# A change to a kernel

A Trainium2 kernel in raw Bass. Each change is traced through the code before it is run; then its result is given, and at the end why.

## The inputs

The reference program's inputs, by name, type and shape:

~~~text
dense_ctx: float32 [2048, 16]
ids: int32 [2048, 32]
tbl_0: float32 [12500, 64]
tbl_1: float32 [1000, 64]
tbl_2: float32 [12500, 64]
tbl_3: float32 [1250, 64]
tbl_4: float32 [1250, 64]
tbl_5: float32 [12500, 64]
tbl_6: float32 [12500, 64]
tbl_7: float32 [12500, 64]
tbl_8: float32 [1250, 64]
tbl_9: float32 [1000, 64]
tbl_10: float32 [12500, 64]
tbl_11: float32 [12500, 64]
tbl_12: float32 [1000, 64]
tbl_13: float32 [1250, 64]
tbl_14: float32 [125000, 64]
tbl_15: float32 [12500, 64]
tbl_16: float32 [12500, 64]
tbl_17: float32 [1250, 64]
tbl_18: float32 [12500, 64]
tbl_19: float32 [1250, 64]
tbl_20: float32 [1000, 64]
tbl_21: float32 [125000, 64]
tbl_22: float32 [1000, 64]
tbl_23: float32 [12500, 64]
tbl_24: float32 [1250, 64]
tbl_25: float32 [1000, 64]
tbl_26: float32 [12500, 64]
tbl_27: float32 [1000, 64]
tbl_28: float32 [1250, 64]
tbl_29: float32 [12500, 64]
tbl_30: float32 [12500, 64]
tbl_31: float32 [12500, 64]
W_top1: float32 [272, 512]
b_top1: float32 [512]
W_top2: float32 [512, 256]
b_top2: float32 [256]
W_top3: float32 [256, 1]
L0_rec_kernel: float32 [64, 496, 64]
L0_rec_W: float32 [256, 496]
L0_rec_b: float32 [256]
~~~

## The kernel

This version passes the check below.

~~~python
from contextlib import ExitStack
import concourse.bass as bass
from concourse import mybir
NUM_FIELDS = 32
EMB = 64
BATCH = 2048
DENSE = 16
D1 = 256
H1 = 512
H2 = 256
P = 128
COLS = 512
DOUBLES = NUM_FIELDS // 2
CHUNK_TILES = (1, 3, 4, 4, 4)
CHUNKS = [(sum(CHUNK_TILES[:i]), tiles) for i, tiles in enumerate(CHUNK_TILES)]
NCHUNKS = len(CHUNKS)
assert sum(CHUNK_TILES) * P == BATCH
SLOTS = []
for _m in range(1, DOUBLES):
    SLOTS += [(_m, _j) for _j in range(_m)]
    if _m % 4 == 3:
        SLOTS += [(_m - 2, None), (_m, None)]
NSLOTS = len(SLOTS)
FIRST_SLOT = {m: SLOTS.index((m, 0)) for m in range(1, DOUBLES)}
SLOT_BLOCK = []
BLOCKS = []
for _m, _j in SLOTS:
    SLOT_BLOCK.append(len(BLOCKS))
    BLOCKS += [(_m, None, 0)] if _j is None else [(_m, _j, 0), (_m, _j, 1)]
NBLOCKS = len(BLOCKS)
NQUADS = NBLOCKS // 4
assert NBLOCKS == 248
GROUP_QUADS = 32
HALVES = 2
QUARTER = 32
NGROUPS = -(-NQUADS // GROUP_QUADS)
PHASE = 2
NPHASES = NSLOTS // PHASE
TURN_EVERY = 2
RING = 3
SUM_LAG = 2
PROD_BLOCKS = 16
PROD_QUADS = PROD_BLOCKS // 4
TURNS_AHEAD = 4
SPARE_AT = NQUADS - (NGROUPS - 1) * GROUP_QUADS
SPARE = 32 - SPARE_AT
assert HALVES * 4 * SPARE == DENSE
NSUMS = NGROUPS * HALVES
LAYER_TERMS = [NSUMS] * 4 + [4] * 2 + [2]
NOUTS = len(LAYER_TERMS)
H1_OUTS, H2_OUTS = 4, 6
FIRST_LAYER_PHASE = 4
K_PIECES = [(1, 3), (4, 5), (6, 7), (8, 9), (10, 11), (12, 13), (14, 14), (15, 15)]
def row_slots(m):
    return [s for s, (row, j) in enumerate(SLOTS) if row == m and j is not None]
def piece_range(piece):
    first, last = K_PIECES[piece]
    start = FIRST_SLOT[first]
    end = FIRST_SLOT[last + 1] if last + 1 < DOUBLES else NSLOTS
    return start, end
def piece_of(s):
    return next(n for n in range(len(K_PIECES)) if piece_range(n)[0] <= s < piece_range(n)[1])
def last_slot_of_double(j):
    return max(s for s, (m, p) in enumerate(SLOTS) if j in (m, p) or (p is None and j == m - 1))
LAST_SLOT = [last_slot_of_double(j) for j in range(DOUBLES)]
def pair_index(r, c):
    return r * NUM_FIELDS - r * (r + 1) // 2 + c - r - 1
def block_pairs(n):
    m, j, half = BLOCKS[n]
    if j is None:
        return (2 * m, 2 * m + 1), (2 * m - 2, 2 * m - 1)
    return (2 * j, 2 * m + half), (2 * j + 1, 2 * m + half)
def sum_rows():
    rows = [0] * (NSUMS * P)
    for n in range(NBLOCKS):
        quad = n // 4
        for half, pair in enumerate(block_pairs(n)):
            rows[(quad // GROUP_QUADS * HALVES + half) * P + n % 4 * 32 + quad % GROUP_QUADS] = pair_index(*pair)
    return rows
def quads_done(phase):
    if phase < 0:
        return 0
    if phase >= NPHASES - 1:
        return NQUADS
    return SLOT_BLOCK[(phase + 1) * PHASE] // 4
def program():
    steps = [("fold", 0, 0)]
    steps += [("turn", 0, j) for j in range(TURNS_AHEAD)]
    for i in range(NCHUNKS):
        for phase in range(NPHASES):
            steps += [("slot", i, s) for s in range(phase * PHASE, (phase + 1) * PHASE)]
            if i == 0:
                turned = [j for j in range(TURNS_AHEAD, DOUBLES) if FIRST_SLOT[j] // PHASE - 1 == phase]
            else:
                turn = TURNS_AHEAD + phase // TURN_EVERY
                turned = [turn] if phase % TURN_EVERY == TURN_EVERY - 1 and turn < DOUBLES else []
            steps += [("turn", i, j) for j in turned]
            turn = (phase - NPHASES) // TURN_EVERY + TURNS_AHEAD
            if i + 1 < NCHUNKS and phase % TURN_EVERY == TURN_EVERY - 1 and turn >= 0:
                steps.append(("turn", i + 1, turn))
            if phase < SUM_LAG and i > 0:
                late = range(quads_done(NPHASES - 1 + phase - SUM_LAG), quads_done(NPHASES + phase - SUM_LAG))
                steps += [("sum", i - 1, q) for q in late]
            done = range(quads_done(phase - SUM_LAG - 1), quads_done(phase - SUM_LAG))
            steps += [("sum", i, q) for q in done]
            k = (phase - FIRST_LAYER_PHASE) // TURN_EVERY
            if i > 0 and phase % TURN_EVERY == TURN_EVERY - 1 and 0 <= k < NOUTS:
                steps.append(("layer", i - 1, k))
    steps += [("sum", NCHUNKS - 1, q) for q in range(quads_done(NPHASES - 1 - SUM_LAG), NQUADS)]
    steps += [("layer", NCHUNKS - 1, k) for k in range(NOUTS)]
    return steps
PROGRAM = program()
RING_USES = [step for step in PROGRAM if step[0] in ("slot", "turn", "layer")]
RING_USE = {step: n for n, step in enumerate(RING_USES)}
TURN_USE = {step[1:]: n for n, step in enumerate(step for step in PROGRAM if step[0] == "turn")}
def ring_bank(kind, i, which):
    return 2 * (RING_USE[kind, i, which] % RING)
def wait(engine, semaphore, count):
    if count > 0:
        engine.wait_ge(semaphore, count)
def build(nc, tables, ids, dense_t, k_slots, w_cols, l0_b, w_top1, b_top1, w_top2, b_top2, w_top3, out):
    fp32 = mybir.dt.float32
    i32 = mybir.dt.int32
    u32 = mybir.dt.uint32
    ALU = mybir.AluOpType
    ACT = mybir.ActivationFunctionType
    with ExitStack() as ctx:
        def sb(name, shape, dt=fp32):
            return ctx.enter_context(nc.sbuf_tensor(name, shape, dt))
        def psum(name, shape):
            return ctx.enter_context(nc.psum_tensor(name, shape, fp32))
        def sem(name):
            return ctx.enter_context(nc.semaphore(name))
        k_sb = sb("k_sb", [P, NSLOTS, P])
        emb = sb("emb", [P, DOUBLES, 4, 2, EMB])
        emb_t = sb("emb_t", [P, DOUBLES, COLS])
        prod = sb("prod", [P, PROD_BLOCKS, COLS])
        ids_sb = sb("ids_sb", [P, BATCH // P, NUM_FIELDS], i32)
        ident = sb("ident", [P, P])
        row_sel = sb("row_sel", [P, 63])
        w_comb_sb = sb("w_comb_sb", [P, NSUMS, H1])
        b_comb_sb = sb("b_comb_sb", [P, H1 // P])
        w2_sb = sb("w2_sb", [P, H1 // P, H2])
        w3_sb = sb("w3_sb", [P, H2 // P])
        l0_b_sb = sb("l0_b_sb", [P, D1 // P])
        b1_sb = sb("b1_sb", [P, H1 // P])
        b2_sb = sb("b2_sb", [P, H2 // P])
        sums_sb = sb("sums_sb", [P, NSUMS, COLS])
        h1_sb = sb("h1_sb", [P, H1 // P, COLS])
        h2_sb = sb("h2_sb", [P, H2 // P, COLS])
        y_sb = sb("y_sb", [1, BATCH])
        w_cols_sb, w1_sb = h1_sb[:, 0:D1 // P, :], h1_sb[:, D1 // P:, :]
        bilinear = psum("bilinear", [P, 2 * RING, COLS])
        sums = psum("sums", [P, HALVES, COLS])
        s_ids = [sem(f"s_ids{n}") for n in range(2)]
        s_k = [sem(f"s_k{n}") for n in range(len(K_PIECES))]
        s_factors = sem("s_factors")
        s_weights = sem("s_weights")
        s_consts = sem("s_consts")
        s_ident = sem("s_ident")
        s_folded = sem("s_folded")
        s_folded_out = sem("s_folded_out")
        s_gathered = [sem(f"s_gathered{j}") for j in range(DOUBLES)]
        s_turned = sem("s_turned")
        s_emb_t = sem("s_emb_t")
        s_bilinear = sem("s_bilinear")
        s_prod = sem("s_prod")
        s_summed = sem("s_summed")
        s_sums_out = sem("s_sums_out")
        s_dense = sem("s_dense")
        s_layer = sem("s_layer")
        s_layer_out = sem("s_layer_out")
        s_stored = sem("s_stored")
        def cols(i):
            return CHUNKS[i][1] * P
        def gathered_count(i):
            return 32 * (CHUNKS[i][0] + CHUNKS[i][1])
        block = ctx.enter_context(nc.Block())
        @block.sync
        def _(sp):
            ids_by_tile = ids.rearrange("(t p) f -> p t f", p=P)
            first = CHUNK_TILES[0]
            sp.dma_start(ids_sb[:, 0:first, :], ids_by_tile[:, 0:first, :]).then_inc(s_ids[0], 16)
            for piece in range(len(K_PIECES)):
                start, end = piece_range(piece)
                sp.dma_start(k_sb[:, start:end, :], k_slots[:, start:end, :]).then_inc(s_k[piece], 16)
                if piece == 0:
                    sp.dma_start(ids_sb[:, first:, :], ids_by_tile[:, first:, :]).then_inc(s_ids[1], 16)
            for i in range(NCHUNKS):
                at = CHUNKS[i][0] * P
                sp.wait_ge(s_sums_out, (i + 1) * NSUMS)
                for b in range(8):
                    row = 32 * (b % 4) + SPARE_AT
                    sp.dma_start(sums_sb[row:row + SPARE, NSUMS - HALVES + b // 4, 0:cols(i)],
                                 dense_t[b * SPARE:(b + 1) * SPARE, at:at + cols(i)]).then_inc(s_dense, 16)
            sp.wait_ge(s_layer_out, NCHUNKS * NOUTS)
            sp.dma_start(out, y_sb[:]).then_inc(s_stored, 16)
            sp.wait_ge(s_stored, 16)
        @block.gpsimd
        def _(pool):
            pool.wait_ge(s_ids[0], 16)
            for i, (start, tiles) in enumerate(CHUNKS):
                if i == 1:
                    pool.wait_ge(s_consts, 1)
                    pool.wait_ge(s_ids[1], 16)
                for j in range(DOUBLES):
                    if i > 0:
                        pool.wait_ge(s_turned, TURN_USE[i - 1, j] + 1)
                    for f in (2 * j, 2 * j + 1):
                        for t in range(tiles):
                            nc.gpsimd.indirect_dma_start(
                                emb[:, j, t, f % 2, :], None, tables[f],
                                bass.IndirectOffsetOnAxis(ap=ids_sb[:, start + t, f:f + 1].bitcast(u32), axis=0),
                            ).then_inc(s_gathered[j], 16)
                    if i == 0 and j == 0:
                        pool.wait_ge(s_consts, 1)
                        nc.gpsimd.affine_select(out=ident[:], in_=ident[:], compare_op=ALU.not_equal, fill=1.0,
                                                base=0, pattern=[[-1, P]], channel_multiplier=1).then_inc(s_ident, 1)
        @block.scalar
        def _(act):
            factors = (
                (w_cols_sb, w_cols.rearrange("(k p) n -> p k n", p=P)),
                (w1_sb, w_top1[0:D1, :].rearrange("(k p) n -> p k n", p=P)),
                (l0_b_sb[:], l0_b),
                (b1_sb[:], b_top1),
            )
            for dst, src in factors:
                act.dma_start(dst, src).then_inc(s_factors, 16)
            weights = [
                (w2_sb[:], w_top2.rearrange("(g p) n -> p g n", p=P)),
                (w3_sb[:], w_top3),
                (b2_sb[:], b_top2),
            ]
            for b in range(8):
                row = 32 * (b % 4) + SPARE_AT
                weights.append((w_comb_sb[row:row + SPARE, NSUMS - HALVES + b // 4, :],
                                w_top1[D1 + b * SPARE:D1 + (b + 1) * SPARE, :]))
            for dst, src in weights:
                act.dma_start(dst, src).then_inc(s_weights, 16)
            def turn_out(i, j):
                act.wait_ge(s_turned, TURN_USE[i, j] + 1)
                if i > 0:
                    act.wait_ge(s_prod, (i - 1) * NSLOTS + LAST_SLOT[j] + 1)
                nc.scalar.activation(emb_t[:, j, 0:cols(i)], bilinear[:, ring_bank("turn", i, j), 0:cols(i)],
                                     ACT.Copy).then_inc(s_emb_t, 1)
            def group_out(i, g):
                act.wait_ge(s_summed, i * NQUADS + min(GROUP_QUADS * (g + 1), NQUADS))
                wait(act, s_layer, (i - 1) * NOUTS + H1_OUTS)
                for half in range(HALVES):
                    nc.scalar.activation(sums_sb[:, g * HALVES + half, 0:cols(i)], sums[:, half, 0:cols(i)],
                                         ACT.Copy).then_inc(s_sums_out, 1)
            def layer_out(i, k):
                n = cols(i)
                source = bilinear[:, ring_bank("layer", i, k), 0:n]
                act.wait_ge(s_layer, i * NOUTS + k + 1)
                if k < H1_OUTS:
                    nc.scalar.activation(h1_sb[:, k, 0:n], source, ACT.Relu,
                                         bias=b_comb_sb[:, k:k + 1]).then_inc(s_layer_out, 1)
                elif k < H2_OUTS:
                    m = k - H1_OUTS
                    nc.scalar.activation(h2_sb[:, m, 0:n], source, ACT.Relu,
                                         bias=b2_sb[:, m:m + 1]).then_inc(s_layer_out, 1)
                else:
                    at = CHUNKS[i][0] * P
                    nc.scalar.activation(y_sb[:, at:at + n], source[0:1, :], ACT.Copy).then_inc(s_layer_out, 1)
            for kind, i, which in PROGRAM:
                if kind == "turn":
                    turn_out(i, which)
                elif kind == "sum" and ((which + 1) % GROUP_QUADS == 0 or which == NQUADS - 1):
                    group_out(i, which // GROUP_QUADS)
                elif kind == "layer":
                    layer_out(i, which)
        @block.vector
        def _(dve):
            nc.vector.memset(ident[:], 0.0).then_inc(s_consts, 1)
            nc.vector.memset(row_sel[:], 0.0).then_inc(s_consts, 1)
            dve.wait_ge(s_consts, 2)
            nc.vector.memset(row_sel[:, 31:32], 1.0).then_inc(s_consts, 1)
            dve.wait_ge(s_factors, 16 * 4)
            dve.wait_ge(s_folded, 1)
            nc.vector.tensor_tensor(b_comb_sb[:], bilinear[:, NSUMS, 0:H1 // P], b1_sb[:], ALU.add).then_inc(s_folded_out, 1)
            for at, g in enumerate(reversed(range(NSUMS))):
                dve.wait_ge(s_folded, at + 2)
                if g >= NSUMS - HALVES:
                    parts_out = [slice(32 * b, 32 * b + SPARE_AT) for b in range(4)]
                else:
                    parts_out = [slice(0, P)]
                for rows in parts_out:
                    last = nc.vector.tensor_copy(w_comb_sb[rows, g, :], bilinear[rows, g, :])
                last.then_inc(s_folded_out, 1)
            def multiply(i, s):
                m, j = SLOTS[s]
                n = cols(i)
                g = i * NSLOTS + s
                bank = ring_bank("slot", i, s)
                quad = i * NQUADS + SLOT_BLOCK[s] // 4
                at = (i * NBLOCKS + SLOT_BLOCK[s]) % PROD_BLOCKS
                wait(dve, s_summed, quad - PROD_QUADS + 1)
                dve.wait_ge(s_bilinear, g + 1)
                if j is None:
                    nc.vector.tensor_tensor(prod[EMB:P, at, 0:n], bilinear[EMB:P, bank, 0:n],
                                            emb_t[EMB:P, m - 1, 0:n], ALU.mult)
                    last = nc.vector.tensor_tensor(prod[0:EMB, at, 0:n], bilinear[0:EMB, bank + 1, 0:n],
                                                   emb_t[0:EMB, m, 0:n], ALU.mult)
                else:
                    last = nc.vector.tensor_tensor(prod[:, at:at + 2, 0:n], bilinear[:, bank:bank + 2, 0:n],
                                                   emb_t[:, j:j + 1, 0:n].to_broadcast([P, 2, n]), ALU.mult)
                last.then_inc(s_prod, 1)
            for kind, i, which in PROGRAM:
                if kind == "slot":
                    multiply(i, which)
        @block.tensor
        def _(pe):
            def fold():
                pe.wait_ge(s_factors, 16 * 4)
                for m in range(H1 // P):
                    for k in range(D1 // P):
                        last = nc.tensor.matmul(bilinear[:, NSUMS, m:m + 1], w1_sb[:, k, m * P:(m + 1) * P],
                                                l0_b_sb[:, k:k + 1], start=k == 0, stop=k == D1 // P - 1)
                last.then_inc(s_folded, 1)
                for g in reversed(range(NSUMS)):
                    for k in range(D1 // P):
                        last = nc.tensor.matmul(bilinear[:, g, :], w_cols_sb[:, k, g * P:(g + 1) * P], w1_sb[:, k, :],
                                                start=k == 0, stop=k == D1 // P - 1)
                    last.then_inc(s_folded, 1)
                pe.wait_ge(s_consts, 3)
                pe.wait_ge(s_ident, 1)
                pe.wait_ge(s_folded_out, 1 + NSUMS)
            def ring_free(kind, i, which):
                use = RING_USE[kind, i, which] - RING
                if use < 0:
                    return
                kind, i, which = RING_USES[use]
                if kind == "slot":
                    pe.wait_ge(s_prod, i * NSLOTS + which + 1)
                elif kind == "turn":
                    pe.wait_ge(s_emb_t, TURN_USE[i, which] + 1)
                else:
                    pe.wait_ge(s_layer_out, i * NOUTS + which + 1)
            def turn(i, j):
                ring_free("turn", i, j)
                pe.wait_ge(s_gathered[j], gathered_count(i))
                for t in range(CHUNKS[i][1]):
                    last = nc.tensor.transpose(bilinear[:, ring_bank("turn", i, j), t * P:(t + 1) * P],
                                               emb[:, j, t, :, :], ident[:])
                last.then_inc(s_turned, 1)
            def slot(i, s):
                m, j = SLOTS[s]
                n = cols(i)
                bank = ring_bank("slot", i, s)
                if i == 0 and (s == 0 or piece_of(s) != piece_of(s - 1)):
                    pe.wait_ge(s_k[piece_of(s)], 16)
                if j == 0:
                    pe.wait_ge(s_emb_t, TURN_USE[i, m] + 1)
                ring_free("slot", i, s)
                low = m if j is not None else m - 1
                for row, double in ((0, low), (EMB, m)):
                    for col in range(0, P, QUARTER):
                        last = nc.tensor.matmul(bilinear[col:col + QUARTER, bank + row // EMB, 0:n],
                                                k_sb[row:row + EMB, s, col:col + QUARTER],
                                                emb_t[row:row + EMB, double, 0:n], start=True, stop=True,
                                                tile_position=(row, col))
                last.then_inc(s_bilinear, 1)
            def slot_of_block(n):
                return max(s for s in range(NSLOTS) if SLOT_BLOCK[s] <= n)
            def sum_quad(i, quad):
                n = cols(i)
                group, pos = divmod(quad, GROUP_QUADS)
                if pos == 0:
                    wait(pe, s_sums_out, i * NSUMS + group * HALVES)
                pe.wait_ge(s_prod, i * NSLOTS + slot_of_block(4 * quad + 3) + 1)
                at = (i * NBLOCKS + 4 * quad) % PROD_BLOCKS
                for half in range(HALVES):
                    rows = slice(half * EMB, (half + 1) * EMB)
                    for b in range(4):
                        last = nc.tensor.matmul(sums[32 * b:32 * b + 32, half, 0:n], row_sel[rows, 31 - pos:63 - pos],
                                                prod[rows, at + b, 0:n], start=pos == 0,
                                                stop=pos == GROUP_QUADS - 1 or quad == NQUADS - 1,
                                                tile_position=(half * EMB, 32 * b))
                last.then_inc(s_summed, 1)
            def layer(i, k):
                n = cols(i)
                if i == 0 and k == 0:
                    pe.wait_ge(s_weights, 16 * 11)
                ring_free("layer", i, k)
                if k < H1_OUTS:
                    pe.wait_ge(s_sums_out, (i + 1) * NSUMS)
                elif k < H2_OUTS:
                    pe.wait_ge(s_layer_out, i * NOUTS + H1_OUTS)
                else:
                    pe.wait_ge(s_layer_out, i * NOUTS + H2_OUTS)
                for term in range(LAYER_TERMS[k]):
                    if k < H1_OUTS:
                        if term == NSUMS - HALVES:
                            pe.wait_ge(s_dense, (i + 1) * (16 * 8))
                        weights, x = w_comb_sb[:, term, k * P:(k + 1) * P], sums_sb[:, term, 0:n]
                    elif k < H2_OUTS:
                        weights, x = w2_sb[:, term, (k - H1_OUTS) * P:(k - H1_OUTS + 1) * P], h1_sb[:, term, 0:n]
                    else:
                        weights, x = w3_sb[:, term:term + 1], h2_sb[:, term, 0:n]
                    last = nc.tensor.matmul(bilinear[0:weights.shape[1], ring_bank("layer", i, k), 0:n], weights, x,
                                            start=term == 0, stop=term == LAYER_TERMS[k] - 1)
                last.then_inc(s_layer, 1)
            for kind, i, which in PROGRAM:
                if kind == "fold":
                    fold()
                elif kind == "turn":
                    turn(i, which)
                elif kind == "slot":
                    slot(i, which)
                elif kind == "sum":
                    sum_quad(i, which)
                elif kind == "layer":
                    layer(i, which)
def kernel(**inputs):
    import numpy as np
    import concourse.bacc as bacc
    from concourse.bass_utils import run_bass_kernel_spmd
    nc = bacc.Bacc("TRN2", target_bir_lowering=False, num_devices=1)
    arrays = {}
    def give(name, a):
        a = np.ascontiguousarray(a)
        arrays[name] = a
        return nc.dram_tensor(name, a.shape, mybir.dt.from_np(a.dtype), kind="ExternalInput").ap()
    def columns(v):
        return np.asarray(v).reshape(-1, P).T
    tables = [give(f"table_{f}", inputs[f"tbl_{f}"]) for f in range(NUM_FIELDS)]
    ids = give("ids", inputs["ids"])
    dense_t = give("dense_t", np.asarray(inputs["dense_ctx"]).T)
    k = np.asarray(inputs["L0_rec_kernel"])
    operands = np.zeros((2, EMB, NSLOTS, 2, EMB), k.dtype)
    for s, (m, j) in enumerate(SLOTS):
        if j is None:
            operands[0, :, s, 1] = k[:, pair_index(2 * m - 2, 2 * m - 1), :].T
            operands[1, :, s, 0] = k[:, pair_index(2 * m, 2 * m + 1), :]
        else:
            for half in range(2):
                for r in range(2):
                    operands[half, :, s, r] = k[:, pair_index(2 * j + r, 2 * m + half), :]
    k_slots = give("k_slots", operands.reshape(P, NSLOTS, P))
    w_cols = give("w_cols", np.asarray(inputs["L0_rec_W"])[:, sum_rows()])
    l0_b = give("l0_b", columns(inputs["L0_rec_b"]))
    w_top1 = give("w_top1", inputs["W_top1"])
    b_top1 = give("b_top1", columns(inputs["b_top1"]))
    w_top2 = give("w_top2", inputs["W_top2"])
    b_top2 = give("b_top2", columns(inputs["b_top2"]))
    w_top3 = give("w_top3", columns(inputs["W_top3"]))
    out = nc.dram_tensor("out", (1, BATCH), mybir.dt.float32, kind="ExternalOutput").ap()
    build(nc, tables, ids, dense_t, k_slots, w_cols, l0_b, w_top1, b_top1, w_top2, b_top2, w_top3, out)
    r = run_bass_kernel_spmd(nc, [arrays], core_ids=[0])
    return np.asarray(r.results[0]["out"]).reshape(BATCH, 1)
~~~

## The check

Each version is built for the chip and then run in the instruction-level simulator with its race detector on. The run must end, and the outputs must be finite and agree with the reference within bounds. A version can fail by a data race, a semaphore race, a deadlock, NaN or inf, wrong values, a read of memory that it has not written, or a refusal by the build. The simulator fills memory that was never written with NaN and refuses most reads of bytes that still belong to an earlier tile. The race detector takes semaphore waits and drains, with what follows from them, as order. Queue order serves between TensorE's matmuls and transposes, except in the row-tile case below; on another engine it does not order a compute instruction's write after an earlier compute instruction's read, whatever the distance. It also counts as data races, when nothing orders them, two engines on one PSUM bank and 32-partition quadrant, reads included; two matmuls from different row tiles of one tiling mode into one bank and quadrant; and two Pool instructions in which different Q7 cores both read or both write the same 16 partitions, the cores being counted from each operand's start partition. A wait on an engine's compute instruction covers its earlier compute instructions. Most reads of SBUF or PSUM bytes last written under another tensor's name are refused, padding included.

## Change 1, to the kernel above

~~~diff
--- before.py
+++ after.py
@@ -15,13 +15,19 @@
 CHUNKS = [(sum(CHUNK_TILES[:i]), tiles) for i, tiles in enumerate(CHUNK_TILES)]
 NCHUNKS = len(CHUNKS)
 assert sum(CHUNK_TILES) * P == BATCH
-SLOTS = []
+BATCHED_FIELDS = 8
+BATCHED_DOUBLES = BATCHED_FIELDS // 2
+FIRST_BATCHED = 8
+BATCHED = BATCHED_FIELDS * 2 * (DOUBLES - FIRST_BATCHED)
+OPERANDS = []
 for _m in range(1, DOUBLES):
-    SLOTS += [(_m, _j) for _j in range(_m)]
+    OPERANDS += [(_m, _j) for _j in range(_m)]
     if _m % 4 == 3:
-        SLOTS += [(_m - 2, None), (_m, None)]
+        OPERANDS += [(_m - 2, None), (_m, None)]
+NOPERANDS = len(OPERANDS)
+FIRST_OPERAND = {m: OPERANDS.index((m, 0)) for m in range(1, DOUBLES)}
+SLOTS = [(m, j) for m, j in OPERANDS if m < FIRST_BATCHED or j is None or j >= BATCHED_DOUBLES]
 NSLOTS = len(SLOTS)
-FIRST_SLOT = {m: SLOTS.index((m, 0)) for m in range(1, DOUBLES)}
 SLOT_BLOCK = []
 BLOCKS = []
 for _m, _j in SLOTS:
@@ -29,37 +35,40 @@
     BLOCKS += [(_m, None, 0)] if _j is None else [(_m, _j, 0), (_m, _j, 1)]
 NBLOCKS = len(BLOCKS)
 NQUADS = NBLOCKS // 4
-assert NBLOCKS == 248
+assert NBLOCKS % 4 == 0 and 2 * NBLOCKS + BATCHED == 496
 GROUP_QUADS = 32
 HALVES = 2
 QUARTER = 32
 NGROUPS = -(-NQUADS // GROUP_QUADS)
-PHASE = 2
-NPHASES = NSLOTS // PHASE
-TURN_EVERY = 2
 RING = 3
-SUM_LAG = 2
-PROD_BLOCKS = 16
+SUM_LAG = 4
+PROD_BLOCKS = 12
 PROD_QUADS = PROD_BLOCKS // 4
+BATCH_PRODS = 3
 TURNS_AHEAD = 4
-SPARE_AT = NQUADS - (NGROUPS - 1) * GROUP_QUADS
+TURN_EVERY = 4
+FIRST_LAYER = 8
+LAYER_EVERY = 4
+FIRST_BATCH_AFTER = 20
+LAST_BATCH_BEFORE = 10
+REDUCE_LAG = 2
+BATCHED_AT = NQUADS - (NGROUPS - 1) * GROUP_QUADS
+BATCHED_ROWS = BATCHED // (HALVES * 4)
+SPARE_AT = BATCHED_AT + BATCHED_ROWS
 SPARE = 32 - SPARE_AT
-assert HALVES * 4 * SPARE == DENSE
+assert HALVES * 4 * SPARE == DENSE and BATCHED_ROWS % BATCHED_FIELDS == 0
 NSUMS = NGROUPS * HALVES
 LAYER_TERMS = [NSUMS] * 4 + [4] * 2 + [2]
 NOUTS = len(LAYER_TERMS)
 H1_OUTS, H2_OUTS = 4, 6
-FIRST_LAYER_PHASE = 4
 K_PIECES = [(1, 3), (4, 5), (6, 7), (8, 9), (10, 11), (12, 13), (14, 14), (15, 15)]
-def row_slots(m):
-    return [s for s, (row, j) in enumerate(SLOTS) if row == m and j is not None]
 def piece_range(piece):
     first, last = K_PIECES[piece]
-    start = FIRST_SLOT[first]
-    end = FIRST_SLOT[last + 1] if last + 1 < DOUBLES else NSLOTS
+    start = FIRST_OPERAND[first]
+    end = FIRST_OPERAND[last + 1] if last + 1 < DOUBLES else NOPERANDS
     return start, end
-def piece_of(s):
-    return next(n for n in range(len(K_PIECES)) if piece_range(n)[0] <= s < piece_range(n)[1])
+def piece_of_row(m):
+    return next(n for n, (first, last) in enumerate(K_PIECES) if first <= m <= last)
 def last_slot_of_double(j):
     return max(s for s, (m, p) in enumerate(SLOTS) if j in (m, p) or (p is None and j == m - 1))
 LAST_SLOT = [last_slot_of_double(j) for j in range(DOUBLES)]
@@ -70,49 +79,80 @@
     if j is None:
         return (2 * m, 2 * m + 1), (2 * m - 2, 2 * m - 1)
     return (2 * j, 2 * m + half), (2 * j + 1, 2 * m + half)
+def batched_row(m, c):
+    half, n = divmod(((m - FIRST_BATCHED) * 2 + c) * BATCHED_FIELDS, 4 * BATCHED_ROWS)
+    return half, n // BATCHED_ROWS * 32 + BATCHED_AT + n % BATCHED_ROWS
 def sum_rows():
     rows = [0] * (NSUMS * P)
     for n in range(NBLOCKS):
         quad = n // 4
         for half, pair in enumerate(block_pairs(n)):
             rows[(quad // GROUP_QUADS * HALVES + half) * P + n % 4 * 32 + quad % GROUP_QUADS] = pair_index(*pair)
+    for m in range(FIRST_BATCHED, DOUBLES):
+        for c in range(2):
+            half, row = batched_row(m, c)
+            for r in range(BATCHED_FIELDS):
+                rows[(NSUMS - HALVES + half) * P + row + r] = pair_index(r, 2 * m + c)
     return rows
-def quads_done(phase):
-    if phase < 0:
-        return 0
-    if phase >= NPHASES - 1:
-        return NQUADS
-    return SLOT_BLOCK[(phase + 1) * PHASE] // 4
+def units(i):
+    tiles = CHUNKS[i][1]
+    batches = [(m, t) for m in range(FIRST_BATCHED, DOUBLES) for t in range(tiles)]
+    after = SLOTS.index((FIRST_BATCHED, BATCHED_DOUBLES)) if i == 0 else FIRST_BATCH_AFTER
+    order, done = [], 0
+    for s in range(NSLOTS):
+        order.append(("slot", i, s))
+        while done < len(batches) and after + done * (NSLOTS - LAST_BATCH_BEFORE - after) / len(batches) <= s:
+            order.append(("batch", i, batches[done]))
+            done += 1
+    order += [("batch", i, b) for b in batches[done:]]
+    return order
+def row_of(unit):
+    kind, i, which = unit
+    return SLOTS[which][0] if kind == "slot" else which[0]
+UNITS = [units(i) for i in range(NCHUNKS)]
+ALL_UNITS = [unit for order in UNITS for unit in order]
+FIRST_OF_ROW = [{m: next(u for u in order if row_of(u) == m) for m in range(1, DOUBLES)} for order in UNITS]
+def last_slot_of_quad(quad):
+    return max(s for s in range(NSLOTS) if SLOT_BLOCK[s] <= 4 * quad + 3)
 def program():
     steps = [("fold", 0, 0)]
     steps += [("turn", 0, j) for j in range(TURNS_AHEAD)]
-    for i in range(NCHUNKS):
-        for phase in range(NPHASES):
-            steps += [("slot", i, s) for s in range(phase * PHASE, (phase + 1) * PHASE)]
-            if i == 0:
-                turned = [j for j in range(TURNS_AHEAD, DOUBLES) if FIRST_SLOT[j] // PHASE - 1 == phase]
-            else:
-                turn = TURNS_AHEAD + phase // TURN_EVERY
-                turned = [turn] if phase % TURN_EVERY == TURN_EVERY - 1 and turn < DOUBLES else []
-            steps += [("turn", i, j) for j in turned]
-            turn = (phase - NPHASES) // TURN_EVERY + TURNS_AHEAD
-            if i + 1 < NCHUNKS and phase % TURN_EVERY == TURN_EVERY - 1 and turn >= 0:
+    sums, reduces = [], []
+    for at, (kind, i, which) in enumerate(ALL_UNITS):
+        steps.append((kind, i, which))
+        if kind == "slot":
+            quads = [q for q in range(NQUADS) if last_slot_of_quad(q) == which]
+            sums += [(at + SUM_LAG, ("sum", i, q)) for q in quads]
+            if which == NSLOTS - 1:
+                sums.append((at + SUM_LAG + 1, ("join", i, 0)))
+            if i > 0 and which % TURN_EVERY == TURN_EVERY - 1 and TURNS_AHEAD + which // TURN_EVERY < DOUBLES:
+                steps.append(("turn", i, TURNS_AHEAD + which // TURN_EVERY))
+            turn = (which - NSLOTS) // TURN_EVERY + TURNS_AHEAD
+            if i + 1 < NCHUNKS and which % TURN_EVERY == TURN_EVERY - 1 and turn >= 0:
                 steps.append(("turn", i + 1, turn))
-            if phase < SUM_LAG and i > 0:
-                late = range(quads_done(NPHASES - 1 + phase - SUM_LAG), quads_done(NPHASES + phase - SUM_LAG))
-                steps += [("sum", i - 1, q) for q in late]
-            done = range(quads_done(phase - SUM_LAG - 1), quads_done(phase - SUM_LAG))
-            steps += [("sum", i, q) for q in done]
-            k = (phase - FIRST_LAYER_PHASE) // TURN_EVERY
-            if i > 0 and phase % TURN_EVERY == TURN_EVERY - 1 and 0 <= k < NOUTS:
+            k = (which - FIRST_LAYER) // LAYER_EVERY
+            if i > 0 and which % LAYER_EVERY == LAYER_EVERY - 1 and 0 <= k < NOUTS:
                 steps.append(("layer", i - 1, k))
-    steps += [("sum", NCHUNKS - 1, q) for q in range(quads_done(NPHASES - 1 - SUM_LAG), NQUADS)]
+        else:
+            reduces += [(at + REDUCE_LAG * (half + 1), ("reduce", i, (*which, half))) for half in range(HALVES)]
+        if i == 0:
+            ahead = ALL_UNITS[at + 1:at + 4]
+            steps += [("turn", 0, row_of(u)) for u in ahead[-1:] if u[1] == 0 and row_of(u) >= TURNS_AHEAD
+                      and FIRST_OF_ROW[0][row_of(u)] == u]
+        while reduces and reduces[0][0] <= at:
+            steps.append(reduces.pop(0)[1])
+        while sums and sums[0][0] <= at:
+            steps.append(sums.pop(0)[1])
+    steps += [step for at, step in reduces] + [step for at, step in sums]
     steps += [("layer", NCHUNKS - 1, k) for k in range(NOUTS)]
     return steps
 PROGRAM = program()
-RING_USES = [step for step in PROGRAM if step[0] in ("slot", "turn", "layer")]
+RING_USES = [step for step in PROGRAM if step[0] in ("slot", "batch", "turn", "layer")]
 RING_USE = {step: n for n, step in enumerate(RING_USES)}
 TURN_USE = {step[1:]: n for n, step in enumerate(step for step in PROGRAM if step[0] == "turn")}
+BATCH_USE = {step[1:]: n for n, step in enumerate(step for step in PROGRAM if step[0] == "batch")}
+REDUCE_USE = {step[1:]: n for n, step in enumerate(step for step in PROGRAM if step[0] == "reduce")}
+BATCHES_TO = [sum(1 for i, b in BATCH_USE if i < chunk) for chunk in range(NCHUNKS + 1)]
 def ring_bank(kind, i, which):
     return 2 * (RING_USE[kind, i, which] % RING)
 def wait(engine, semaphore, count):
@@ -131,10 +171,13 @@
             return ctx.enter_context(nc.psum_tensor(name, shape, fp32))
         def sem(name):
             return ctx.enter_context(nc.semaphore(name))
-        k_sb = sb("k_sb", [P, NSLOTS, P])
-        emb = sb("emb", [P, DOUBLES, 4, 2, EMB])
+        k_sb = sb("k_sb", [P, NOPERANDS, P])
+        emb_first = sb("emb_first", [P, 2, 4, BATCHED_FIELDS, EMB])
+        emb = sb("emb", [P, DOUBLES - BATCHED_DOUBLES, 4, 2, EMB])
         emb_t = sb("emb_t", [P, DOUBLES, COLS])
         prod = sb("prod", [P, PROD_BLOCKS, COLS])
+        batch_prod = sb("batch_prod", [P, BATCH_PRODS, 2, COLS])
+        batch_sums = sb("batch_sums", [P, 4, HALVES, P])
         ids_sb = sb("ids_sb", [P, BATCH // P, NUM_FIELDS], i32)
         ident = sb("ident", [P, P])
         row_sel = sb("row_sel", [P, 63])
@@ -147,8 +190,8 @@
         b2_sb = sb("b2_sb", [P, H2 // P])
         sums_sb = sb("sums_sb", [P, NSUMS, COLS])
         h1_sb = sb("h1_sb", [P, H1 // P, COLS])
-        h2_sb = sb("h2_sb", [P, H2 // P, COLS])
-        y_sb = sb("y_sb", [1, BATCH])
+        h2_sb = sums_sb[:, 0:H2 // P, :]
+        y_sb = h1_sb[0:1, 0, :]
         w_cols_sb, w1_sb = h1_sb[:, 0:D1 // P, :], h1_sb[:, D1 // P:, :]
         bilinear = psum("bilinear", [P, 2 * RING, COLS])
         sums = psum("sums", [P, HALVES, COLS])
@@ -160,11 +203,16 @@
         s_ident = sem("s_ident")
         s_folded = sem("s_folded")
         s_folded_out = sem("s_folded_out")
-        s_gathered = [sem(f"s_gathered{j}") for j in range(DOUBLES)]
+        s_gathered_first = [[sem(f"s_gathered_first{n}_{j}") for j in range(BATCHED_DOUBLES)] for n in range(2)]
+        s_gathered = [sem(f"s_gathered{j}") for j in range(BATCHED_DOUBLES, DOUBLES)]
         s_turned = sem("s_turned")
         s_emb_t = sem("s_emb_t")
         s_bilinear = sem("s_bilinear")
         s_prod = sem("s_prod")
+        s_batch = sem("s_batch")
+        s_batch_prod = sem("s_batch_prod")
+        s_reduced = sem("s_reduced")
+        s_joined = sem("s_joined")
         s_summed = sem("s_summed")
         s_sums_out = sem("s_sums_out")
         s_dense = sem("s_dense")
@@ -173,8 +221,14 @@
         s_stored = sem("s_stored")
         def cols(i):
             return CHUNKS[i][1] * P
-        def gathered_count(i):
-            return 32 * (CHUNKS[i][0] + CHUNKS[i][1])
+        def gathered(i, j):
+            if j < BATCHED_DOUBLES:
+                return s_gathered_first[i % 2][j], sum(32 * tiles for _, tiles in CHUNKS[i % 2:i + 1:2])
+            return s_gathered[j - BATCHED_DOUBLES], 32 * (CHUNKS[i][0] + CHUNKS[i][1])
+        def fields_of(i, j, t):
+            if j < BATCHED_DOUBLES:
+                return emb_first[:, i % 2, t, 2 * j:2 * j + 2, :]
+            return emb[:, j - BATCHED_DOUBLES, t, :, :]
         block = ctx.enter_context(nc.Block())
         @block.sync
         def _(sp):
@@ -193,9 +247,9 @@
                     row = 32 * (b % 4) + SPARE_AT
                     sp.dma_start(sums_sb[row:row + SPARE, NSUMS - HALVES + b // 4, 0:cols(i)],
                                  dense_t[b * SPARE:(b + 1) * SPARE, at:at + cols(i)]).then_inc(s_dense, 16)
-            sp.wait_ge(s_layer_out, NCHUNKS * NOUTS)
-            sp.dma_start(out, y_sb[:]).then_inc(s_stored, 16)
-            sp.wait_ge(s_stored, 16)
+                sp.wait_ge(s_layer_out, (i + 1) * NOUTS)
+                sp.dma_start(out[:, at:at + cols(i)], y_sb[:, 0:cols(i)]).then_inc(s_stored, 16)
+            sp.wait_ge(s_stored, NCHUNKS * 16)
         @block.gpsimd
         def _(pool):
             pool.wait_ge(s_ids[0], 16)
@@ -204,14 +258,17 @@
                     pool.wait_ge(s_consts, 1)
                     pool.wait_ge(s_ids[1], 16)
                 for j in range(DOUBLES):
-                    if i > 0:
+                    if j >= BATCHED_DOUBLES and i > 0:
                         pool.wait_ge(s_turned, TURN_USE[i - 1, j] + 1)
+                    elif i > 1:
+                        pool.wait_ge(s_turned, TURN_USE[i - 2, j] + 1)
+                        pool.wait_ge(s_batch_prod, BATCHES_TO[i - 1])
                     for f in (2 * j, 2 * j + 1):
                         for t in range(tiles):
                             nc.gpsimd.indirect_dma_start(
-                                emb[:, j, t, f % 2, :], None, tables[f],
+                                fields_of(i, j, t)[:, f % 2, :], None, tables[f],
                                 bass.IndirectOffsetOnAxis(ap=ids_sb[:, start + t, f:f + 1].bitcast(u32), axis=0),
-                            ).then_inc(s_gathered[j], 16)
+                            ).then_inc(gathered(i, j)[0], 16)
                     if i == 0 and j == 0:
                         pool.wait_ge(s_consts, 1)
                         nc.gpsimd.affine_select(out=ident[:], in_=ident[:], compare_op=ALU.not_equal, fill=1.0,
@@ -241,11 +298,16 @@
                 act.wait_ge(s_turned, TURN_USE[i, j] + 1)
                 if i > 0:
                     act.wait_ge(s_prod, (i - 1) * NSLOTS + LAST_SLOT[j] + 1)
+                    if j >= FIRST_BATCHED:
+                        act.wait_ge(s_batch_prod, BATCH_USE[i - 1, (j, CHUNKS[i - 1][1] - 1)] + 1)
                 nc.scalar.activation(emb_t[:, j, 0:cols(i)], bilinear[:, ring_bank("turn", i, j), 0:cols(i)],
                                      ACT.Copy).then_inc(s_emb_t, 1)
             def group_out(i, g):
-                act.wait_ge(s_summed, i * NQUADS + min(GROUP_QUADS * (g + 1), NQUADS))
-                wait(act, s_layer, (i - 1) * NOUTS + H1_OUTS)
+                if g < NGROUPS - 1:
+                    act.wait_ge(s_summed, i * NQUADS + GROUP_QUADS * (g + 1))
+                else:
+                    act.wait_ge(s_joined, i + 1)
+                wait(act, s_layer, i * NOUTS)
                 for half in range(HALVES):
                     nc.scalar.activation(sums_sb[:, g * HALVES + half, 0:cols(i)], sums[:, half, 0:cols(i)],
                                          ACT.Copy).then_inc(s_sums_out, 1)
@@ -253,6 +315,8 @@
                 n = cols(i)
                 source = bilinear[:, ring_bank("layer", i, k), 0:n]
                 act.wait_ge(s_layer, i * NOUTS + k + 1)
+                if k == 0:
+                    wait(act, s_stored, i * 16)
                 if k < H1_OUTS:
                     nc.scalar.activation(h1_sb[:, k, 0:n], source, ACT.Relu,
                                          bias=b_comb_sb[:, k:k + 1]).then_inc(s_layer_out, 1)
@@ -261,13 +325,28 @@
                     nc.scalar.activation(h2_sb[:, m, 0:n], source, ACT.Relu,
                                          bias=b2_sb[:, m:m + 1]).then_inc(s_layer_out, 1)
                 else:
-                    at = CHUNKS[i][0] * P
-                    nc.scalar.activation(y_sb[:, at:at + n], source[0:1, :], ACT.Copy).then_inc(s_layer_out, 1)
+                    nc.scalar.activation(y_sb[:, 0:n], source[0:1, :], ACT.Copy).then_inc(s_layer_out, 1)
+            def reduce(i, m, t, c):
+                use = BATCH_USE[i, (m, t)]
+                act.wait_ge(s_batch_prod, use + 1)
+                if REDUCE_USE[i, (m, t, c)] == 2 * BATCHES_TO[i]:
+                    wait(act, s_joined, i)
+                half, row = batched_row(m, c)
+                for f in range(BATCHED_FIELDS):
+                    products = batch_prod[:, use % BATCH_PRODS, c, f * EMB:(f + 1) * EMB]
+                    last = nc.scalar.activation(products, products, ACT.Copy,
+                                                accum_out=batch_sums[:, t, half, row + f:row + f + 1])
+                last.then_inc(s_reduced, 1)
+            act.wait_ge(s_consts, 4)
             for kind, i, which in PROGRAM:
                 if kind == "turn":
                     turn_out(i, which)
-                elif kind == "sum" and ((which + 1) % GROUP_QUADS == 0 or which == NQUADS - 1):
+                elif kind == "sum" and (which + 1) % GROUP_QUADS == 0:
                     group_out(i, which // GROUP_QUADS)
+                elif kind == "join":
+                    group_out(i, NGROUPS - 1)
+                elif kind == "reduce":
+                    reduce(i, *which)
                 elif kind == "layer":
                     layer_out(i, which)
         @block.vector
@@ -276,6 +355,7 @@
             nc.vector.memset(row_sel[:], 0.0).then_inc(s_consts, 1)
             dve.wait_ge(s_consts, 2)
             nc.vector.memset(row_sel[:, 31:32], 1.0).then_inc(s_consts, 1)
+            nc.vector.memset(batch_sums[:], 0.0).then_inc(s_consts, 1)
             dve.wait_ge(s_factors, 16 * 4)
             dve.wait_ge(s_folded, 1)
             nc.vector.tensor_tensor(b_comb_sb[:], bilinear[:, NSUMS, 0:H1 // P], b1_sb[:], ALU.add).then_inc(s_folded_out, 1)
@@ -306,9 +386,19 @@
                     last = nc.vector.tensor_tensor(prod[:, at:at + 2, 0:n], bilinear[:, bank:bank + 2, 0:n],
                                                    emb_t[:, j:j + 1, 0:n].to_broadcast([P, 2, n]), ALU.mult)
                 last.then_inc(s_prod, 1)
+            def multiply_batch(i, m, t):
+                use = BATCH_USE[i, (m, t)]
+                bank = ring_bank("batch", i, (m, t))
+                wait(dve, s_reduced, 2 * (use - BATCH_PRODS + 1))
+                dve.wait_ge(s_batch, use + 1)
+                first = emb_first[:, i % 2, t, :, :].rearrange("p f e -> p (f e)").unsqueeze(1)
+                nc.vector.tensor_tensor(batch_prod[:, use % BATCH_PRODS, :, :], bilinear[:, bank:bank + 2, :],
+                                        first.to_broadcast([P, 2, COLS]), ALU.mult).then_inc(s_batch_prod, 1)
             for kind, i, which in PROGRAM:
                 if kind == "slot":
                     multiply(i, which)
+                elif kind == "batch":
+                    multiply_batch(i, *which)
         @block.tensor
         def _(pe):
             def fold():
@@ -323,7 +413,7 @@
                         last = nc.tensor.matmul(bilinear[:, g, :], w_cols_sb[:, k, g * P:(g + 1) * P], w1_sb[:, k, :],
                                                 start=k == 0, stop=k == D1 // P - 1)
                     last.then_inc(s_folded, 1)
-                pe.wait_ge(s_consts, 3)
+                pe.wait_ge(s_consts, 4)
                 pe.wait_ge(s_ident, 1)
                 pe.wait_ge(s_folded_out, 1 + NSUMS)
             def ring_free(kind, i, which):
@@ -333,49 +423,74 @@
                 kind, i, which = RING_USES[use]
                 if kind == "slot":
                     pe.wait_ge(s_prod, i * NSLOTS + which + 1)
+                elif kind == "batch":
+                    pe.wait_ge(s_batch_prod, BATCH_USE[i, which] + 1)
                 elif kind == "turn":
                     pe.wait_ge(s_emb_t, TURN_USE[i, which] + 1)
                 else:
                     pe.wait_ge(s_layer_out, i * NOUTS + which + 1)
             def turn(i, j):
                 ring_free("turn", i, j)
-                pe.wait_ge(s_gathered[j], gathered_count(i))
+                pe.wait_ge(*gathered(i, j))
                 for t in range(CHUNKS[i][1]):
                     last = nc.tensor.transpose(bilinear[:, ring_bank("turn", i, j), t * P:(t + 1) * P],
-                                               emb[:, j, t, :, :], ident[:])
+                                               fields_of(i, j, t), ident[:])
                 last.then_inc(s_turned, 1)
+            def row_ready(unit):
+                m, i = row_of(unit), unit[1]
+                if FIRST_OF_ROW[i][m] == unit:
+                    if i == 0:
+                        pe.wait_ge(s_k[piece_of_row(m)], 16)
+                    pe.wait_ge(s_emb_t, TURN_USE[i, m] + 1)
             def slot(i, s):
                 m, j = SLOTS[s]
                 n = cols(i)
                 bank = ring_bank("slot", i, s)
-                if i == 0 and (s == 0 or piece_of(s) != piece_of(s - 1)):
-                    pe.wait_ge(s_k[piece_of(s)], 16)
-                if j == 0:
-                    pe.wait_ge(s_emb_t, TURN_USE[i, m] + 1)
+                operand = OPERANDS.index((m, j))
+                row_ready(("slot", i, s))
                 ring_free("slot", i, s)
                 low = m if j is not None else m - 1
                 for row, double in ((0, low), (EMB, m)):
                     for col in range(0, P, QUARTER):
                         last = nc.tensor.matmul(bilinear[col:col + QUARTER, bank + row // EMB, 0:n],
-                                                k_sb[row:row + EMB, s, col:col + QUARTER],
+                                                k_sb[row:row + EMB, operand, col:col + QUARTER],
                                                 emb_t[row:row + EMB, double, 0:n], start=True, stop=True,
                                                 tile_position=(row, col))
                 last.then_inc(s_bilinear, 1)
-            def slot_of_block(n):
-                return max(s for s in range(NSLOTS) if SLOT_BLOCK[s] <= n)
+            def batch(i, m, t):
+                bank = ring_bank("batch", i, (m, t))
+                operand = FIRST_OPERAND[m]
+                row_ready(("batch", i, (m, t)))
+                ring_free("batch", i, (m, t))
+                for row in (0, EMB):
+                    for col in range(0, P, QUARTER):
+                        last = nc.tensor.matmul(bilinear[col:col + QUARTER, bank + row // EMB, :],
+                                                emb_t[row:row + EMB, m, t * P + col:t * P + col + QUARTER],
+                                                k_sb[row:row + EMB, operand:operand + BATCHED_DOUBLES, :],
+                                                start=True, stop=True, tile_position=(row, col))
+                last.then_inc(s_batch, 1)
+            def join(i):
+                pe.wait_ge(s_reduced, 2 * BATCHES_TO[i + 1])
+                for half in range(HALVES):
+                    for t in range(CHUNKS[i][1]):
+                        for col in range(0, P, QUARTER):
+                            last = nc.tensor.matmul(sums[col:col + QUARTER, half, t * P:(t + 1) * P],
+                                                    batch_sums[:, t, half, col:col + QUARTER], ident[:],
+                                                    start=False, stop=t == CHUNKS[i][1] - 1, tile_position=(0, col))
+                last.then_inc(s_joined, 1)
             def sum_quad(i, quad):
                 n = cols(i)
                 group, pos = divmod(quad, GROUP_QUADS)
                 if pos == 0:
                     wait(pe, s_sums_out, i * NSUMS + group * HALVES)
-                pe.wait_ge(s_prod, i * NSLOTS + slot_of_block(4 * quad + 3) + 1)
+                pe.wait_ge(s_prod, i * NSLOTS + last_slot_of_quad(quad) + 1)
                 at = (i * NBLOCKS + 4 * quad) % PROD_BLOCKS
                 for half in range(HALVES):
                     rows = slice(half * EMB, (half + 1) * EMB)
                     for b in range(4):
                         last = nc.tensor.matmul(sums[32 * b:32 * b + 32, half, 0:n], row_sel[rows, 31 - pos:63 - pos],
                                                 prod[rows, at + b, 0:n], start=pos == 0,
-                                                stop=pos == GROUP_QUADS - 1 or quad == NQUADS - 1,
+                                                stop=pos == GROUP_QUADS - 1,
                                                 tile_position=(half * EMB, 32 * b))
                 last.then_inc(s_summed, 1)
             def layer(i, k):
@@ -408,8 +523,12 @@
                     turn(i, which)
                 elif kind == "slot":
                     slot(i, which)
+                elif kind == "batch":
+                    batch(i, *which)
                 elif kind == "sum":
                     sum_quad(i, which)
+                elif kind == "join":
+                    join(i)
                 elif kind == "layer":
                     layer(i, which)
 def kernel(**inputs):
@@ -428,8 +547,8 @@
     ids = give("ids", inputs["ids"])
     dense_t = give("dense_t", np.asarray(inputs["dense_ctx"]).T)
     k = np.asarray(inputs["L0_rec_kernel"])
-    operands = np.zeros((2, EMB, NSLOTS, 2, EMB), k.dtype)
-    for s, (m, j) in enumerate(SLOTS):
+    operands = np.zeros((2, EMB, NOPERANDS, 2, EMB), k.dtype)
+    for s, (m, j) in enumerate(OPERANDS):
         if j is None:
             operands[0, :, s, 1] = k[:, pair_index(2 * m - 2, 2 * m - 1), :].T
             operands[1, :, s, 0] = k[:, pair_index(2 * m, 2 * m + 1), :]
@@ -437,7 +556,7 @@
             for half in range(2):
                 for r in range(2):
                     operands[half, :, s, r] = k[:, pair_index(2 * j + r, 2 * m + half), :]
-    k_slots = give("k_slots", operands.reshape(P, NSLOTS, P))
+    k_slots = give("k_slots", operands.reshape(P, NOPERANDS, P))
     w_cols = give("w_cols", np.asarray(inputs["L0_rec_W"])[:, sum_rows()])
     l0_b = give("l0_b", columns(inputs["L0_rec_b"]))
     w_top1 = give("w_top1", inputs["W_top1"])
~~~

### Trace

1. The hunks in order.
- Constants: `OPERANDS` (all operand pairs) split from `SLOTS` (fewer), `SUM_LAG` 4, `PROD_BLOCKS` 12, new batched rows, `SPARE_AT` moved.
- Helpers: `piece_of_row`, `batched_row`, `units`, `FIRST_OF_ROW`; `program()` gains `batch`, `reduce`, `join`.
- Tensors: new `emb_first`, `batch_prod`, `batch_sums`; `h2_sb` becomes a view of `sums_sb`, `y_sb` a view of `h1_sb`.
- Semaphores: `s_gathered_first` by parity, `s_batch`, `s_batch_prod`, `s_reduced`, `s_joined`.
- Sync: output stored per chunk. Pool: gathers for doubles 0-3 are double-buffered.
- Scalar: `reduce` with `accum_out`, new waits. Vector: a fourth memset, `multiply_batch`. Tensor: `batch`, `join`, `row_ready`.
- Host: `k_slots` laid out by `OPERANDS`.

2. Constants. `OPERANDS` has 120 + 8 = 128 entries; removing 8 rows x 4 leaves 96 slots. Blocks: 88*2 + 8 = 184, quads 46, `BATCHED` 128; 2*184 + 128 = 496. `BATCHED_AT` 14, `BATCHED_ROWS` 16, `SPARE_AT` 30, `SPARE` 2, 2*4*2 = 16. Both asserts hold; `NSUMS` stays 4.

3. Space per partition: k_sb 65536, emb_first 16384, emb 24576, emb_t 32768, prod 24576, batch_prod 12288, batch_sums 4096, ids 2048, ident 512, row_sel 252, w_comb 8192, w2 4096, sums 8192, h1 8192, small vectors 56. Total 211764. The Trainium skill's SBUF page gives about 208 KiB usable, 212992 bytes. About 1,200 bytes remain, which padding of a few small tensors does not use up. It fits, narrowly. PSUM is still 6 + 2 banks.

4. Arithmetic of `batch`. Stationary `emb_t[row:row + EMB, m, ...]` is field 2m or 2m+1 for 32 samples; moving `k_sb[row:row + EMB, operand:operand + BATCHED_DOUBLES, :]` is (m,0)..(m,3), 512 columns ordered j, r, e. The product has sample on partitions and field 2j+r, element e in columns, which matches `emb_first[:, i % 2, t, :, :]` flattened. Bank `bank + row // EMB` is c. Row tiles 0 and 64 write different banks, so no row-tile collision. Vector reads one PSUM operand and one SBUF operand: legal.

5. Rows. For m=8, c=0: half 0, row 14; c=1: n=8, row 22; m=9, c=0: n=16, row 46. m=15, c=1: 120 gives half 1, n=56, row 118, up to 125. `sum_rows` writes the same rows with `pair_index(r, 2 * m + c)`. The fold copies 32b to 32b+29, and dense weights fill 30 and 31. Consistent.

6. Does `join` accumulate properly? Quad 32 has `start=pos == 0`, so bits are cleared and set for all n columns in each quadrant. The PSUM page says a matmul without `first_mm` adds where the bit is set; `start=False` in `join` therefore adds `batch_sums` transposed. Its other rows are zero from the memset, seen by Scalar through `act.wait_ge(s_consts, 4)`. `stop` now falls on join's last t in every quadrant.

7. Is `join` a row-tile conflict with `sum_quad`? `sum_quad` uses 64-row tiles at 0 and 64; `join` uses K=128 at (0, col), spanning all row groups. That is another tiling mode, so queue order serves. Scalar reads the last group's `sums` only after `act.wait_ge(s_joined, i + 1)`, and the next group starts after `s_sums_out`.

8. Row starts in slots: row 4 at 8, 5 at 12, 6 at 17, 7 at 23, 8 at 32, 9 at 36, 10 at 41, 11 at 47, 12 at 56, 13 at 64, 14 at 73, 15 at 83. For i>0, turn j follows slot 4(j-4)+3: turn 4 after 3, turn 8 after 19, turn 15 after 47. Batches of row m begin at 20 + 8.25(m-8): row 8 after slot 20, row 9 after 29, row 15 after 78. All follow their turns. In chunk 0 batches fall after 32, 39, 46, 53, 59, 66, 73, 80; row 15's first unit is its batch, and the three-ahead rule places turn 15 after slot 78. `row_ready` tests that same first unit.

9. K pieces. Operand (9, None) lies in piece (10, 11) though `row_of` gives 9. Its slot is 54, and row 10's first unit already waited for that piece on the same engine. Closed by `pe.wait_ge(s_k[piece_of_row(m)], 16)`.

10. `prod` with three quads: a deadlock? Vector needs quads through Q-3 summed before writing Q. The last slot of Q-3 is unit a, and its sum follows unit a+4; quads Q-2 and Q-1 hold at least two slots each, so Q starts at a+5 or later. The sum precedes in PE order. 46 quads per chunk keep the modulo count continuous, and a two-block slot starts at an even `at`, at most 10.

11. `batch_prod`: use u waits for `2 * (use - BATCH_PRODS + 1)` reductions, both halves of u-3. Batches are at least three units apart, so use u is at a+9 or later, while the second reduction of u-3 is placed at a+4. Each wait points to an earlier program step.

12. `batch_sums`: the first reduction of chunk i has index `2 * BATCHES_TO[i]` and waits for i joins. Reductions are FIFO, so that index is right. Join i sits five units after the chunk's last slot, and the last batch follows slot 84 or earlier; the next chunk's first batch follows slot 20 (chunk 1 likewise). `pe.wait_ge(s_reduced, 2 * BATCHES_TO[i + 1])` covers all writes. The in-place Copy reads and writes the same bytes in one instruction. Per the Trainium skill's activation-table page, the accumulator output adds results along the free dimension; each call targets its own column, provided it starts afresh, which the printed lines do not show.

13. `emb_first`: Vector has no gather wait. PE waits on `gathered(i, j)` for turns 0-3 before any batch of chunk i, and Vector waits `s_batch`, so order follows. Reuse in chunk i waits for turn (i-2, j) and `BATCHES_TO[i - 1]` products, covering both readers. Counts: chunk 2, j=0: 32*(1+4) = 160 on parity 0, equal to increments 32 + 128. Chunk 2's increments cannot start before chunk 0's turn passed its wait.

14. `emb_t` reuse: for j>=8 `turn_out` adds the wait for the last batch of row j in the prior chunk. For j=0..3 the last reader is row 7 (slots 23 to 26), earlier than turns after 83, 87, 91, 95. Closed.

15. Does `h2_sb` in `sums_sb[:, 0:2]` clobber live data? Layer 4's output is written after `s_layer` reaches i*7+5, so layers 0-3 have read the sums. The next group 0 waits `wait(act, s_layer, i * NOUTS)`, that is after layer 6 of chunk i-1; that layer sits at slot 35 and quad 31 well after slot 60, so no cycle. Dense DMAs touch indices 2 and 3.

16. `y_sb` in `h1_sb`: written after layer 6, hence after layers 4 and 5 read h1. The store waits `s_layer_out`; the next k=0 write waits `wait(act, s_stored, i * 16)`. SP issues dense i only after store i-1, which needs only layers of i-1. No cycle and no semaphore overlap. Views keep the tensor name.

17. Ring: `ring_free` has a case for batch and Vector runs slots and batches in program order. Remaining doubts are builder acceptance of a 3-D moving operand beside a 2-D output, `accum_out` with Copy, and the small SBUF margin. None is shown refused.

18. Forecast: pass. The riskiest new access is the reuse of `sums_sb` and `h1_sb` as h2 and y, closed by the `s_layer` and `s_stored` waits; next is the `join` accumulation, closed by the bits that quad 32 sets. No access was found unordered.

Verdict before the run: it passes the check (chance of passing: 82 in 100).

### Result

The version passed the check. It also gave the right result on a Trainium2 chip.

## Why change 1 passed

A near version failed with a semaphore race:

~~~text
SemaphoreRace: PE (I-6331) waits for semaphore $116 s_gathered0 >= 32, which can be met by Pool (I-123) (incremented it to 16), Pool (I-126) (incremented it to 32) and also by Pool (I-225) (incremented it to 48), Pool (I-228) (incremented it to 64): on hardware the wait may pass after either.
~~~

From that version to this one (the hunks that bear on the fault; 4 others are left out):

~~~diff
--- before.py
+++ after.py
@@ -203,5 +204,6 @@
         s_folded = sem("s_folded")
         s_folded_out = sem("s_folded_out")
-        s_gathered = [sem(f"s_gathered{j}") for j in range(DOUBLES)]
+        s_gathered_first = [[sem(f"s_gathered_first{n}_{j}") for j in range(BATCHED_DOUBLES)] for n in range(2)]
+        s_gathered = [sem(f"s_gathered{j}") for j in range(BATCHED_DOUBLES, DOUBLES)]
         s_turned = sem("s_turned")
         s_emb_t = sem("s_emb_t")
@@ -220,6 +222,8 @@
         def cols(i):
             return CHUNKS[i][1] * P
-        def gathered_count(i):
-            return 32 * (CHUNKS[i][0] + CHUNKS[i][1])
+        def gathered(i, j):
+            if j < BATCHED_DOUBLES:
+                return s_gathered_first[i % 2][j], sum(32 * tiles for _, tiles in CHUNKS[i % 2:i + 1:2])
+            return s_gathered[j - BATCHED_DOUBLES], 32 * (CHUNKS[i][0] + CHUNKS[i][1])
         def fields_of(i, j, t):
             if j < BATCHED_DOUBLES:
@@ -265,5 +269,5 @@
                                 fields_of(i, j, t)[:, f % 2, :], None, tables[f],
                                 bass.IndirectOffsetOnAxis(ap=ids_sb[:, start + t, f:f + 1].bitcast(u32), axis=0),
-                            ).then_inc(s_gathered[j], 16)
+                            ).then_inc(gathered(i, j)[0], 16)
                     if i == 0 and j == 0:
                         pool.wait_ge(s_consts, 1)
@@ -428,5 +432,5 @@
             def turn(i, j):
                 ring_free("turn", i, j)
-                pe.wait_ge(s_gathered[j], gathered_count(i))
+                pe.wait_ge(*gathered(i, j))
                 for t in range(CHUNKS[i][1]):
                     last = nc.tensor.transpose(bilinear[:, ring_bank("turn", i, j), t * P:(t + 1) * P],
~~~

The place where it could most easily have broken is the gather count of doubles 0 to 3. Their buffer is now double, `emb_first[:, i % 2, t, ...]`, and Pool waits for an earlier turn only under `elif i > 1`, so chunk 1 gathers double 0 without waiting for turn (0, 0).

The near version kept one `s_gathered[j]` for all chunks. Chunk 0 has one tile, so double 0 brings it to 16 and 32; chunk 1 adds 48, 64 and more. The message names PE's wait `>= 32` and Pool's increments to 16, 32, 48 and 64. The Trainium skill's DMA page gives the rule: engine completions of a later DMA can fill the count before an earlier one has landed, so each in-flight slot needs its own semaphore.

`s_gathered_first[i % 2][j]` supplies that. Chunk 2 shares parity 0 with chunk 0, but its gathers first wait `s_turned` for turn (0, j), which follows PE's wait; its target is 32 + 128 = 160. In the earlier kernel, `TURN_USE[i - 1, j] + 1` before every gather after chunk 0 protected the shared semaphore.

The near version on a chip is not run; the passing version gave the right result there.

The trace in hindsight. Step 13 decided it: parity counts of 160, and "Chunk 2's increments cannot start before chunk 0's turn passed its wait". Recounted and confirmed: 211764 bytes, 96 slots, 46 quads, chunk 0 batches after slots 32 to 80, layer 6 at slot 35.

Step 12 rested on an assumption about `accum_out`, "provided it starts afresh"; the right result on the chip settles it, as the columns are reused each chunk. Step 17's doubts, the 3-D moving operand, `accum_out` with Copy and the about 1,200 spare bytes, are settled by the pass. Step 18 ranked the `sums_sb` and `h1_sb` views first; the one message printed concerns the gathers of step 13.

To carry over. When a gather buffer is doubled and the wait on the previous chunk is relaxed, check that increments of the chunk now in flight cannot meet the older chunk's wait; where they can, give each buffer half its own semaphore, with reuse gated on the reader that passed the wait.
